# A change to a kernel

A Trainium2 kernel in raw Bass. Each change is traced through the code before it is run; then its result is given, and at the end why.

## The inputs

The reference program's inputs, by name, type and shape:

~~~text
L0_attn_x: float32 [2, 1024, 256]
L0_attn_norm_w: float32 [256]
L0_attn_norm_b: float32 [256]
L0_attn_x_proj_w: float32 [256, 256]
L0_attn_dt_proj_w: float32 [256, 128]
L0_attn_dt_proj_b: float32 [256]
L0_attn_A_log: float32 [256, 64]
L0_attn_D_param: float32 [256]
L0_attn_out_proj_w: float32 [256, 256]
L0_ffn_gate_w: float32 [64, 256]
L0_ffn_gate_bias: float32 [64]
L0_ffn_w_up_shared: float32 [256, 512]
L0_ffn_w_down_shared: float32 [512, 256]
L0_ffn_w1_experts: float32 [64, 256, 128]
L0_ffn_w2_experts: float32 [64, 128, 256]
~~~

## The kernel

This version passes the check below. Parts that the changes do not touch are left out, as marked.

~~~python
import numpy as np
import concourse.bass as bass
from concourse import mybir
from contextlib import ExitStack
P = 128
T = 2048
NBATCH = 2
L = T // NBATCH
D = 256
N = 64
RANK = 128
PERIOD = 64
EXPERTS, TOPK, GROUPS, TOPG = 64, 6, 8, 4
INTER, SHARED = 128, 512
SCALE = 2.5
EPS = 1e-5
BIG = 1e30
TT = T // P
BLK = 8
CH = D // BLK
PAIRS = CH // 2
SL = NBATCH * PAIRS
GRP = 8
PRE = 1
NPRE = PRE * SL
LATE = (BLK - 1) * SL + 3
MPI = 15
MBUF = 3
NPAIR = MPI * (BLK - 1 - PRE)
NMT = 2 * NPAIR
NXT = NMT + 4
DLEAD, GLEAD = 2, 3
YSTEP = (0, 3, 6, 8, 10, 12, 14, 16, 16)
assert LATE == (BLK - 1) * SL + GLEAD and NMT >= (T * TOPK + EXPERTS * (P - 1)) // P
PARTS = 3
PLOAD = 16 * (2 * PARTS + 1)
RING = 12
def state_space_and_experts(nc, x, xprojT, dtT, vecs, A_l, outT, gateT, gbias, w_up, w_down, w_exp, out):
    f32, bf16 = mybir.dt.float32, mybir.dt.bfloat16
    i32, u32 = mybir.dt.int32, mybir.dt.uint32
    ALU, ACT, AX = mybir.AluOpType, mybir.ActivationFunctionType, mybir.AxisListType
    ctx = ExitStack()
    with ctx:
        def sb(name, shape, dt=f32):
            return ctx.enter_context(nc.sbuf_tensor(name, shape, dt))
        def sem(name):
            return ctx.enter_context(nc.semaphore(name))
        parts_d = nc.dram_tensor("parts_d", (2, PARTS, D + CH, T), bf16, kind="Internal").ap()
        xg_d = nc.dram_tensor("xg_d", (NXT * P, D), f32, kind="Internal").ap()
        xs_d = nc.dram_tensor("xs_d", (T, D), f32, kind="Internal").ap()
        yg_d = nc.dram_tensor("yg_d", (NMT * P, D), f32, kind="Internal").ap()
        ys_d = nc.dram_tensor("ys_d", (D, NBATCH, L), f32, kind="Internal").ap()
        map_d = nc.dram_tensor("map_d", (2 * P, 1), u32, kind="Internal").ap()
        X = sb("X", [P, TT, D])
        XN = sb("XN", [P, TT, D])
# ... lines 56 to 61 left out
        Aneg = sb("Aneg", [P, P + PAIRS])
        Acur = sb("Acur", [P, NBATCH, PAIRS])
        B2 = sb("B2", [P, T])
        CB = sb("CB", [P, NBATCH, PERIOD, 32])
        H = sb("H", [P, 2 * GRP, L])
        U = sb("U", [P, 4, L])
        GS = sb("GS", [P, 2, L])
        PD = sb("PD", [PARTS * CH, NBATCH, L], bf16)
        PG = sb("PG", [PARTS * CH, NBATCH, L], bf16)
        sel = sb("sel", [PARTS * CH, PAIRS, P], bf16)
        YS = sb("YS", [P, 2, P])
        XG = sb("XG", [P, MBUF, 2, D])
        WE = sb("WE", [P, MBUF, 2, 2 * INTER + D])
        W1 = WE[:, :, :, 0:2 * INTER].rearrange("p a u (k i) -> p a u k i", k=2)
        W2 = WE[:, :, :, 2 * INTER:]
        XT = sb("XT", [P, 2, 2, P])
        RL = sb("RL", [P, 2, P])
        AS = sb("AS", [P, 2, P])
        YO = sb("YO", [P, MBUF, 2, D])
        ps = ctx.enter_context(nc.psum_tensor("ps", [P, 8, 512], f32))
# ... lines 82 to 90 left out
        dtg = H[:, 11:13, :]
# ... lines 92 to 95 left out
        wup = WE[:, 0, :, :]
# ... lines 97 to 105 left out
        OH = [H[:, 8 + k // 2, k % 2 * 512:(k % 2 + 1) * 512].bitcast(bf16) for k in range(TOPK)]
# ... lines 107 to 130 left out
        xs_stored = sem("xs_stored")
        zeros_stored = sem("zeros_stored")
        zero_set = sem("zero_set")
        consts = sem("consts")
# ... lines 135 to 153 left out
        parts_stored = sem("parts_stored")
# ... lines 155 to 162 left out
        pchain = sem("pchain")
        aneg_ready = sem("aneg_ready")
        dt_bcast = sem("dt_bcast")
        g_bcast = sem("g_bcast")
        a_ready = sem("a_ready")
        g_used = sem("g_used")
        u_pool = sem("u_pool")
        scan_done = sem("scan_done")
# ... lines 171 to 173 left out
        moe_xT = sem("moe_xT")
        moe_L1 = sem("moe_L1")
        moe_relu = sem("moe_relu")
        moe_sq = sem("moe_sq")
        moe_L2 = sem("moe_L2")
        moe_out = sem("moe_out")
# ... lines 180 to 187 left out
        s_parts = [sem(f"parts_loaded{b}") for b in range(2)]
        s_ys = [sem(f"y_stored{b}") for b in range(2)]
        s_mx = [sem(f"moe_loaded{b}") for b in range(MBUF)]
        s_mo = [sem(f"moe_stored{b}") for b in range(MBUF)]
# ... lines 192 to 194 left out
        def row(n):
            return WE[:, n % RING // 4, n % 4 // 2, n % 2 * D:(n % 2 + 1) * D]
        def at_least_0(value):
            return max(value, 0) if isinstance(value, int) else value
        def vector_tile(i):
            return i < NPRE or i >= LATE or i % 4 == 3
        def on_gpsimd(it, c):
            return not vector_tile(it * SL + c) if isinstance(it, int) else c % 4 != 3
        def by_gpsimd(it, c):
            if isinstance(it, int):
                return sum(not vector_tile(i) for i in range(it * SL + c))
            return (it - PRE) * (SL // 4 * 3) + c // 4 * 3 + min(c % 4, 3)
        def gs_slot(it, c):
            return by_gpsimd(it if isinstance(it, int) else PRE, c) % 2
        def two_g(it, c):
            return isinstance(it, int) and (it * SL + c < NPRE or it * SL + c >= LATE)
        def a_tile(c):
            return ps[:, 2 * (c % 2):2 * (c % 2) + 2, :].rearrange("p a c -> p (a c)")
        def beyond(it, c):
            return isinstance(it, int) and it * SL + c >= BLK * SL
        block = ctx.enter_context(nc.Block())
        JOBS = ([("xnT", q, "act") for q in range(8)] + [("logit", q, "act") for q in range(2)]
# ... lines 217 to 219 left out
        JN = {(k, q): n for n, (k, q, _) in enumerate(JOBS)}
        def job_bank(n):
            return n % 8 if n < 32 else 2 + (n - 32) % 6
        assert JN["dpre", 3] == 25 and JN["dt", 0] == 32
        SH_CUT = (14, 28, 2 * TT)
        STORED = [0, 6, 12, 24]
        def evac_no(n):
            return sum(1 for _, _, c in JOBS[:n + 1] if c == JOBS[n][2])
        @block.sync
        def _(sp):
# ... lines 230 to 253 left out
            def load_parts(block_no, b):
                sp.dma_start(Acur[:, b, :], Aneg[:, bass.ds(block_no * PAIRS, PAIRS)]).then_inc(s_parts[b], 16)
                for kind, dst in ((0, PD), (1, PG)):
                    for a in range(PARTS):
                        sp.dma_start(dst[a * CH:(a + 1) * CH, b, :],
                                     parts_d[kind, a, bass.ds(block_no * CH, CH), b * L:(b + 1) * L])\
                            .then_inc(s_parts[b], 16)
            for q in range(4):
# ... lines 262 to 265 left out
                if q == 2:
                    sp.wait_ge(parts_stored, 16 * STORED[2])
                    sp.wait_ge(aneg_ready, 2)
                    load_parts(0, 0)
                for kind in range(2):
                    sp.wait_ge(split_ready, 2 * q + kind + 1)
                    for a in range(PARTS):
                        src = (prt[:, kind, :] if a == 2 else prt3[:, 2 * kind + a, :])
                        sp.dma_start(parts_d[kind, a, h * P:(h + 1) * P, b * L:(b + 1) * L], src)\
                            .then_inc(parts_stored, 16)
                        if h == 1:
                            sp.dma_start(parts_d[kind, a, D:D + CH, b * L:(b + 1) * L], src[0:CH, :])\
                                .then_inc(parts_stored, 16)
            sp.wait_ge(parts_stored, 16 * (24 + 12))
            def load_expert(m, par):
                sp.dma_start(XG[:, par, :, :],
                             xg_d[bass.ds(m * 2 * P, 2 * P), :].rearrange("(u p) d -> p u d", p=P))\
                    .then_inc(s_mx[par], 16)
                for u in range(2):
                    e = sp.value_load(emap[0:1, bass.ds(m * 2 + u, 1)], min_val=0, max_val=EXPERTS - 1)
                    sp.dma_start(WE[:, par, u, :],
                                 w_exp[bass.ds(e, 1)].rearrange("e p n -> (e p) n")).then_inc(s_mx[par], 16)
            def store_group(F, blk, s):
                par = s // GRP % 2
                sp.wait_ge(y_evac, F + 1)
                b, half = (s // PAIRS), (s // GRP) % 2
                for d2 in range(2):
                    dst = ys_d.rearrange("(k w g q) b (r c) -> k w b q r g c", k=BLK, w=2, q=2, r=PERIOD)
                    dst = dst[bass.ds(blk, 1), half, b, d2].rearrange("k r g c -> (k r) g c")
                    src = YS[d2:P - 1 + d2:2, par, :].rearrange("r (g c) -> r g c", g=GRP)
                    sp.dma_start(dst, src).then_inc(s_ys[par], 16)
            def body(it, moe):
                for s in range(SL):
                    if s % PAIRS == 0:
                        if not beyond(it, s + PAIRS):
                            sp.wait_ge(scan_done, it * SL + s)
                            load_parts(it + s // PAIRS, 1 - s // PAIRS)
                    j = s // 2
                    if moe and s % 2 == 0 and j < MPI:
                        m = (it - PRE) * MPI + j
                        sp.wait_ge(moe_L2, m + 1)
                        load_expert(m + 2, (j + 2) % MBUF)
                    if s % GRP == GRP - 1:
                        F = it * 4 + s // GRP - 1
                        if not (isinstance(F, int) and F < 0):
                            ps_, pblk = ((s - GRP), it) if s >= GRP else (s - GRP + SL, it - 1)
                            store_group(F, pblk, ps_)
                    if moe and s % 2 == 1 and 1 <= j <= MPI:
                        sp.wait_ge(moe_out, (it - PRE) * MPI + j + 2)
                        sp.dma_start(yg_d[bass.ds(((it - PRE) * MPI + j - 1) * 2 * P, 2 * P), :]
                                     .rearrange("(u p) d -> p u d", p=P),
                                     YO[:, (j - 1) % MBUF, :, :]).then_inc(s_mo[(j - 1) % MBUF], 16)
# ... lines 318 to 345 left out
            sp.wait_ge(s_parts[0], PLOAD * BLK)
        @block.gpsimd
        def _(pool):
# ... lines 349 to 354 left out
            pool.wait_ge(pchain, 2)
            for a in range(PARTS):
                pool.wait_ge(consts, a + 1)
                v = sel[a * CH:(a + 1) * CH, :, :].rearrange("p j (h n) -> p j h n", h=2)
                nc.gpsimd.affine_select(out=v, in_=v, compare_op=ALU.not_equal, fill=1.0, base=0,
                                        pattern=[[-2, PAIRS], [-1, 2], [0, N]], channel_multiplier=1)\
                    .then_inc(consts, 1)
            pool.wait_ge(consts, 4)
# ... lines 363 to 381 left out
            def scatter(k, t):
                pool.indirect_dma_start(xg_d, bass.IndirectOffsetOnAxis(ap=slot[:, k, t:t + 1].bitcast(u32), axis=0),
                                        XN[:, t, :], None).then_inc(scattered, 16)
            def body(it):
                for s in range(SL):
                    c = s + GLEAD
                    if not beyond(it, c) and on_gpsimd(it, c):
                        pool.wait_ge(g_used, 2 * (it * SL + c) + 2)
                        pool.wait_ge(scan_done, it * SL + c - 3)
                        b = c // PAIRS % NBATCH
                        nc.gpsimd.tensor_tensor(U[:, c % 4, :], GS[:, gs_slot(it, c), :], B2[:, b * L:(b + 1) * L],
                                                ALU.mult).then_inc(u_pool, 1)
            def add_shared(first, last):
                for t in range(first, last):
                    pool.wait_ge(sh_copied, t + 1)
                    nc.gpsimd.tensor_tensor(X[:, t, :], shared_out[t % 2], X[:, t, :], ALU.add).then_inc(sh_ready, 1)
# ... lines 398 to 422 left out
        def _(act):
# ... lines 424 to 471 left out
            def decay(it, c):
                b, pair = c // PAIRS % NBATCH, c % PAIRS
                if pair == 0:
                    act.wait_ge(s_parts[b], (it + c // SL + 1) * PLOAD)
                act.wait_ge(dt_bcast, it * SL + c + 1)
                nc.scalar.activation(a_tile(c), a_tile(c), ACT.Exp, scale=Acur[:, b, pair:pair + 1]).then_inc(a_ready, 1)
            def copy_g(it, c, k):
                act.wait_ge(g_bcast, 2 * (it * SL + c) + k + 1)
                if k == 0:
                    act.wait_ge(u_pool, by_gpsimd(it, c) + 1)
                nc.scalar.copy(GS[:, gs_slot(it, c), 512 * k:512 * k + 512], ps[:, 4, :]).then_inc(g_used, 1)
            def evac_group(F, par):
                if isinstance(F, int) and F < 0:
                    return
                act.wait_ge(y_filled, F + 1)
                act.wait_ge(s_ys[par], at_least_0((F - par) * 16))
                nc.scalar.copy(YS[:, par, :], ps[:, 7, 0:P]).then_inc(y_evac, 1)
            def body(it, moe):
                for s in range(SL):
                    j, c = s // 2, s + GLEAD
                    m = (it - PRE) * MPI + j
                    if not beyond(it, s + DLEAD):
                        decay(it, s + DLEAD)
                    if moe and s % 2 == 0 and j < MPI:
                        act.wait_ge(moe_T, m + 1)
                        nc.scalar.copy(XT[:, :, :, :].rearrange("p u k t -> p (u k t)"), ps[:, 6, :]).then_inc(moe_xT, 1)
                    if moe and s % 2 == 1 and j < MPI:
                        act.wait_ge(moe_L1, m + 1)
                        nc.scalar.activation(RL[:, :, :], ps[:, 5, 0:2 * P].rearrange("p (u t) -> p u t", u=2), ACT.Relu)\
                            .then_inc(moe_relu, 1)
                    copies = not beyond(it, c) and on_gpsimd(it, c)
                    if copies:
                        copy_g(it, c, 0)
                    if moe and s % 2 == 0 and 1 <= j <= MPI:
                        act.wait_ge(moe_L2, m + 1)
                        act.wait_ge(s_mo[(j - 1) % MBUF], (it - PRE) * (16 * MPI // MBUF) + (j - 1) // MBUF * 16 + 16)
                        nc.scalar.copy(YO[:, (j - 1) % MBUF, :, :].rearrange("p u d -> p (u d)"), ps[:, 6, :])\
                            .then_inc(moe_out, 1)
                    if copies:
                        copy_g(it, c, 1)
                    if s % GRP == GRP - 1:
                        evac_group(it * 4 + s // GRP - 1, (s // GRP - 1) % 2)
# ... lines 514 to 522 left out
        def _(dve):
            count = [0]
            def link(ins):
                count[0] += 1
                ins.then_inc(chain, 1)
                dve.wait_ge(chain, count[0])
            V = nc.vector
# ... lines 530 to 555 left out
            dve.wait_ge(consts, 9)
# ... lines 557 to 663 left out
            for q in range(4):
# ... lines 665 to 678 left out
                V.tensor_tensor(dtg[:, 1, :], dtg[:, 0, :], xn2T[:, h, b * L:(b + 1) * L], ALU.mult)\
# ... lines 680 to 692 left out
            def product(it, c):
                b, i = c // PAIRS % NBATCH, it * SL + c
                dve.wait_ge(scan_done, at_least_0(i - 3))
                if two_g(it, c):
                    dve.wait_ge(g_bcast, 2 * i + 2)
                    V.tensor_tensor(U[:, c % 4, :].rearrange("p (a c) -> p a c", a=2), ps[:, 4:6, :],
                                    B2[:, b * L:(b + 1) * L].rearrange("p (a c) -> p a c", a=2), ALU.mult)\
                        .then_inc(g_used, 2)
                else:
                    for k in range(2):
                        dve.wait_ge(g_bcast, 2 * i + k + 1)
                        V.tensor_tensor(U[:, c % 4, 512 * k:512 * k + 512], ps[:, 4, :],
                                        B2[:, b * L + 512 * k:b * L + 512 * k + 512], ALU.mult).then_inc(g_used, 1)
            def scan(it, s):
                i = it * SL + s
                if isinstance(it, int) and i == GRP:
                    dve.wait_ge(parts_stored, 16 * (24 + 12))
                if s % GRP == 0:
                    dve.wait_ge(y_filled, at_least_0(it * 4 + s // GRP - 1))
                if on_gpsimd(it, s):
                    dve.wait_ge(u_pool, by_gpsimd(it, s) + 3)
                else:
                    dve.wait_ge(g_used, 2 * i + 2)
                dve.wait_ge(a_ready, i + 1)
                V.tensor_tensor_scan(H[:, (s // GRP % 2) * GRP + s % GRP, :],
                                     a_tile(s), U[:, s % 4, :], 0.0, ALU.mult, ALU.add).then_inc(scan_done, 1)
            def body(it, moe):
                for s in range(SL):
                    scan(it, s)
                    j, c = s // 2, s + GLEAD
                    if moe and s % 2 == 0 and 1 <= j <= MPI:
                        dve.wait_ge(moe_relu, (it - PRE) * MPI + j)
                        V.tensor_tensor(AS[:, :, :], RL[:, :, :], ps[:, 5, 0:2 * P].rearrange("p (u t) -> p u t", u=2),
                                        ALU.mult).then_inc(moe_sq, 1)
                    if not beyond(it, c) and not on_gpsimd(it, c):
                        product(it, c)
                    if isinstance(it, int) and it == BLK - 1 and s >= 1:
                        for n in range(TT * TOPK * (s - 1) // (SL - 1), TT * TOPK * s // (SL - 1)):
                            combine(n)
            def combine(n):
                t, k = n // TOPK, n % TOPK
                dve.wait_ge(s_g[n % RING], 16 * (n // RING + 1))
                if n:
                    dve.wait_ge(comb, n)
                else:
                    dve.wait_ge(x_again, 16)
                V.scalar_tensor_tensor(XN[:, t, :], row(n), wn[:, t, k:k + 1], XN[:, t, :], ALU.mult, ALU.add)\
                    .then_inc(comb, 1)
            for c in range(GLEAD):
                product(0, c)
# ... lines 743 to 764 left out
        def _(pe):
# ... lines 766 to 786 left out
            for n, (kind, q, _) in enumerate(JOBS):
# ... lines 788 to 835 left out
                else:
                    if q == 0:
                        pe.wait_ge(oh_ready, TOPK)
                        pe.wait_ge(consts, 9)
# ... lines 840 to 845 left out
            def y_rows(F, s, first, last):
                b = s // PAIRS
                hb = H[:, (s // GRP % 2) * GRP:(s // GRP % 2) * GRP + GRP, :]\
                    .rearrange("p g (c r) -> p g c r", r=PERIOD)
                if first == 0:
                    pe.wait_ge(scan_done, (F + 1) * GRP)
                    pe.wait_ge(y_evac, F)
                for i in range(first, last):
                    for j in range(4):
                        o = ps[32 * j:32 * j + 32, 7, 0:P].rearrange("p (g c) -> p g c", g=GRP)
                        ins = mm(o, CB[:, b, 16 * j + i, :], hb[:, :, :, 16 * j + i], start=(i == 0), stop=(i == 15))
                if last == 16:
                    ins.then_inc(y_filled, 1)
            def bcast_dt(it, c):
                b, pair = c // PAIRS % NBATCH, c % PAIRS
                if pair == 0:
                    pe.wait_ge(s_parts[b], (it + c // SL + 1) * PLOAD)
                pe.wait_ge(scan_done, at_least_0(it * SL + c - 1))
                for k in range(2):
                    ins = mm(ps[:, 2 * (c % 2) + k, :], sel[:, pair, :], PD[:, b, 512 * k:512 * k + 512],
                             start=True, stop=True)
                ins.then_inc(dt_bcast, 1)
            def bcast_g(it, c, halves):
                b, pair = c // PAIRS % NBATCH, c % PAIRS
                if pair == 0 and halves[0] == 0:
                    pe.wait_ge(s_parts[b], (it + c // SL + 1) * PLOAD)
                if isinstance(it, int) and it * SL + c == LATE:
                    pe.wait_ge(moe_sq, NPAIR)
                for k in halves:
                    if k == 0 or not two_g(it, c):
                        pe.wait_ge(g_used, 2 * (it * SL + c) + k)
                    mm(ps[:, 4 + k if two_g(it, c) else 4, :], sel[:, pair, :], PG[:, b, 512 * k:512 * k + 512],
                       start=True, stop=True).then_inc(g_bcast, 1)
            def body(it, moe):
                for s in range(SL):
                    j, c = s // 2, s + GLEAD
                    m = (it - PRE) * MPI + j
                    par = j % MBUF
                    if not beyond(it, s + DLEAD):
                        bcast_dt(it, s + DLEAD)
                    if moe and s % 2 == 0 and j < MPI:
                        pe.wait_ge(s_mx[par], (m - par) * 16 + 48)
                        pe.wait_ge(moe_out, m + 1)
                        for n in range(4):
                            ins = nc.tensor.transpose(ps[:, 6, n * P:(n + 1) * P],
                                                      XG[:, par, n // 2, n % 2 * P:(n % 2 + 1) * P], ident[:, :])
                        ins.then_inc(moe_T, 1)
                    if moe and s % 2 == 1 and j < MPI:
                        pe.wait_ge(moe_xT, m + 1)
                        for u in range(2):
                            for k in range(2):
                                ins = mm(ps[:, 5, u * P:(u + 1) * P], W1[:, par, u, k, :], XT[:, u, k, :],
                                         start=(k == 0), stop=(k == 1))
                        ins.then_inc(moe_L1, 1)
                    F = it * 4 + s // GRP - 1
                    if not (isinstance(F, int) and F < 0) and s % GRP < GRP - 1:
                        y_rows(F, (s // GRP * GRP - GRP) % SL, YSTEP[s % GRP], YSTEP[s % GRP + 1])
                    if not beyond(it, c):
                        bcast_g(it, c, (0, 1) if two_g(it, c) else (0,))
                    if moe and s % 2 == 0 and 1 <= j <= MPI:
                        pe.wait_ge(moe_sq, m)
                        if j < MPI:
                            pe.wait_ge(moe_xT, m + 1)
                        for u in range(2):
                            ins = mm(ps[:, 6, u * D:(u + 1) * D], AS[:, u, :], W2[:, (j - 1) % MBUF, u, :],
                                     start=True, stop=True)
                        ins.then_inc(moe_L2, 1)
                    if not beyond(it, c) and not two_g(it, c):
                        bcast_g(it, c, (1,))
            for c in range(GLEAD):
                bcast_g(0, c, (0, 1))
            for c in range(DLEAD):
                bcast_dt(0, c)
            for it in range(PRE):
# ... lines 920 to 924 left out
            pe.wait_ge(g_used, 2 * BLK * SL)
# ... lines 926 to 934 left out
def kernel(**inputs):
# ... lines 936 to 940 left out
    def rows(m):
        return m.reshape(2, P, -1).transpose(1, 0, 2)
# ... lines 943 to 958 left out
    args = [nc.dram_tensor(k, v.shape, mybir.dt.from_np(v.dtype), kind="ExternalInput").ap() for k, v in arrays.items()]
    args.append(nc.dram_tensor("out_dram", (T, D), mybir.dt.float32, kind="ExternalOutput").ap())
# ... lines 961 to 964 left out
~~~

## The check

Each version is built for the chip and then run in the instruction-level simulator with its race detector on. The run must end, and the outputs must be finite and agree with the reference within bounds. A version can fail by a data race, a semaphore race, a deadlock, NaN or inf, wrong values, a read of memory that it has not written, or a refusal by the build. The simulator fills memory that was never written with NaN and refuses most reads of bytes that still belong to an earlier tile.

## Change 1, to the kernel above

~~~diff
--- before.py
+++ after.py
@@ -23,17 +23,22 @@
 GRP = 8
 PRE = 1
 NPRE = PRE * SL
-LATE = (BLK - 1) * SL + 3
+LATE = (BLK - 1) * SL + 8
+COMB = 9
 MPI = 15
 MBUF = 3
 NPAIR = MPI * (BLK - 1 - PRE)
 NMT = 2 * NPAIR
 NXT = NMT + 4
-DLEAD, GLEAD = 2, 3
+DLEAD, GLEAD, ULEAD = 2, 4, 3
+SUB = 4
+NPK = 4
+NGS = 6
+GSLEAD = 8
 YSTEP = (0, 3, 6, 8, 10, 12, 14, 16, 16)
-assert LATE == (BLK - 1) * SL + GLEAD and NMT >= (T * TOPK + EXPERTS * (P - 1)) // P
+assert LATE == (BLK - 1) * SL + GSLEAD and NMT >= (T * TOPK + EXPERTS * (P - 1)) // P
 PARTS = 3
-PLOAD = 16 * (2 * PARTS + 1)
+ROWS = PARTS * 2 * SUB
 RING = 12
 def state_space_and_experts(nc, x, xprojT, dtT, vecs, A_l, outT, gateT, gbias, w_up, w_down, w_exp, out):
     f32, bf16 = mybir.dt.float32, mybir.dt.bfloat16
@@ -45,10 +50,11 @@
             return ctx.enter_context(nc.sbuf_tensor(name, shape, dt))
         def sem(name):
             return ctx.enter_context(nc.semaphore(name))
-        parts_d = nc.dram_tensor("parts_d", (2, PARTS, D + CH, T), bf16, kind="Internal").ap()
+        parts_d = nc.dram_tensor("parts_d", (2, PARTS, D, T), bf16, kind="Internal").ap()
         xg_d = nc.dram_tensor("xg_d", (NXT * P, D), f32, kind="Internal").ap()
         xs_d = nc.dram_tensor("xs_d", (T, D), f32, kind="Internal").ap()
         yg_d = nc.dram_tensor("yg_d", (NMT * P, D), f32, kind="Internal").ap()
+        g_d = nc.dram_tensor("g_d", (D, NBATCH, L), f32, kind="Internal").ap()
         ys_d = nc.dram_tensor("ys_d", (D, NBATCH, L), f32, kind="Internal").ap()
         map_d = nc.dram_tensor("map_d", (2 * P, 1), u32, kind="Internal").ap()
         X = sb("X", [P, TT, D])
@@ -66,9 +72,8 @@
         H = sb("H", [P, 2 * GRP, L])
         U = sb("U", [P, 4, L])
         GS = sb("GS", [P, 2, L])
-        PD = sb("PD", [PARTS * CH, NBATCH, L], bf16)
-        PG = sb("PG", [PARTS * CH, NBATCH, L], bf16)
-        sel = sb("sel", [PARTS * CH, PAIRS, P], bf16)
+        PK = sb("PK", [P, NPK, 512], bf16)
+        sel = sb("sel", [P, SUB, P], bf16)
         YS = sb("YS", [P, 2, P])
         XG = sb("XG", [P, MBUF, 2, D])
         WE = sb("WE", [P, MBUF, 2, 2 * INTER + D])
@@ -93,6 +98,7 @@
         prt = H[:, 15, :].bitcast(bf16).rearrange("p (a t) -> p a t", a=2)
         XN2 = H[:, 8:12, :].rearrange("p a (b c) -> p (a b) c", c=D)
         prt3 = GS[:, :, :].rearrange("p a t -> p (a t)").bitcast(bf16).rearrange("p (a t) -> p a t", a=4)
+        gslot = [X[:, 4 * n:4 * n + 4, :].rearrange("p a d -> p (a d)") for n in range(4)] + [GS[:, 0, :], GS[:, 1, :]]
         wup = WE[:, 0, :, :]
         wdn = WE[:, 1, :, :].rearrange("p u (k m) -> p (u k) m", k=2)
         hid = [WE[:, 2, 0, :], WE[:, 2, 1, :], XG[:, 0, :, :].rearrange("p u d -> p (u d)"),
@@ -185,7 +191,11 @@
         fin_free = sem("fin_free")
         comb = sem("comb")
         out_ready = sem("out_ready")
-        s_parts = [sem(f"parts_loaded{b}") for b in range(2)]
+        s_acur = [sem(f"decay_rates_loaded{b}") for b in range(2)]
+        s_pk = [sem(f"parts_loaded{n}") for n in range(NPK)]
+        s_gs = [sem(f"g_rows_loaded{n}") for n in range(NGS)]
+        g_stored = sem("g_stored")
+        sel_ready = sem("sel_ready")
         s_ys = [sem(f"y_stored{b}") for b in range(2)]
         s_mx = [sem(f"moe_loaded{b}") for b in range(MBUF)]
         s_mo = [sem(f"moe_stored{b}") for b in range(MBUF)]
@@ -204,10 +214,16 @@
             if isinstance(it, int):
                 return sum(not vector_tile(i) for i in range(it * SL + c))
             return (it - PRE) * (SL // 4 * 3) + c // 4 * 3 + min(c % 4, 3)
+        def by_vector(it, c):
+            if isinstance(it, int):
+                return sum(vector_tile(i) for i in range(it * SL + c))
+            return NPRE + (it - PRE) * (SL // 4) + c // 4
         def gs_slot(it, c):
-            return by_gpsimd(it if isinstance(it, int) else PRE, c) % 2
+            return by_gpsimd(it if isinstance(it, int) else PRE, c) % NGS
         def two_g(it, c):
             return isinstance(it, int) and (it * SL + c < NPRE or it * SL + c >= LATE)
+        def half_g(it, c):
+            return not two_g(it, c) and not on_gpsimd(it, c)
         def a_tile(c):
             return ps[:, 2 * (c % 2):2 * (c % 2) + 2, :].rearrange("p a c -> p (a c)")
         def beyond(it, c):
@@ -222,7 +238,7 @@
             return n % 8 if n < 32 else 2 + (n - 32) % 6
         assert JN["dpre", 3] == 25 and JN["dt", 0] == 32
         SH_CUT = (14, 28, 2 * TT)
-        STORED = [0, 6, 12, 24]
+        STORED = [0, 6, 12, 18]
         def evac_no(n):
             return sum(1 for _, _, c in JOBS[:n + 1] if c == JOBS[n][2])
         @block.sync
@@ -251,13 +267,21 @@
             sp.wait_ge(map_stored, 32)
             sp.dma_start(emap[:, :], map_d.rearrange("a b -> b a")).then_inc(map_loaded, 16)
             sp.wait_ge(map_loaded, 16)
-            def load_parts(block_no, b):
-                sp.dma_start(Acur[:, b, :], Aneg[:, bass.ds(block_no * PAIRS, PAIRS)]).then_inc(s_parts[b], 16)
-                for kind, dst in ((0, PD), (1, PG)):
-                    for a in range(PARTS):
-                        sp.dma_start(dst[a * CH:(a + 1) * CH, b, :],
-                                     parts_d[kind, a, bass.ds(block_no * CH, CH), b * L:(b + 1) * L])\
-                            .then_inc(s_parts[b], 16)
+            def load_rates(block_no, b):
+                sp.dma_start(Acur[:, b, :], Aneg[:, bass.ds(block_no * PAIRS, PAIRS)]).then_inc(s_acur[b], 16)
+            def load_sub(block_no, q):
+                b, ch = q // (PAIRS // SUB), q % (PAIRS // SUB) * 2 * SUB
+                for g in range(4):
+                    t0 = b * L + 512 * (g % 2)
+                    sp.dma_start(PK[32 * g:32 * g + ROWS, q % NPK, :],
+                                 parts_d[g // 2, :, bass.ds(block_no * CH + ch, 2 * SUB), t0:t0 + 512])\
+                        .then_inc(s_pk[q % NPK], 16)
+            def load_g(block_no, c, slot_no):
+                b, pair = c // PAIRS % NBATCH, c % PAIRS
+                for d2 in (1, 0):
+                    sp.dma_start(gslot[slot_no][d2 * N:(d2 + 1) * N, :],
+                                 g_d[bass.ds(block_no * CH + 2 * pair + d2, 1), b, :].broadcast_to((N, L)))\
+                        .then_inc(s_gs[slot_no], 16)
             for q in range(4):
                 h, b = q // 2, q % 2
                 if q == 3:
@@ -266,17 +290,20 @@
                 if q == 2:
                     sp.wait_ge(parts_stored, 16 * STORED[2])
                     sp.wait_ge(aneg_ready, 2)
-                    load_parts(0, 0)
+                    load_rates(0, 0)
+                    for n in range(NPK - 1):
+                        load_sub(0, n)
                 for kind in range(2):
                     sp.wait_ge(split_ready, 2 * q + kind + 1)
                     for a in range(PARTS):
                         src = (prt[:, kind, :] if a == 2 else prt3[:, 2 * kind + a, :])
                         sp.dma_start(parts_d[kind, a, h * P:(h + 1) * P, b * L:(b + 1) * L], src)\
                             .then_inc(parts_stored, 16)
-                        if h == 1:
-                            sp.dma_start(parts_d[kind, a, D:D + CH, b * L:(b + 1) * L], src[0:CH, :])\
-                                .then_inc(parts_stored, 16)
-            sp.wait_ge(parts_stored, 16 * (24 + 12))
+                    if kind == 1:
+                        sp.dma_start(g_d[h * P:(h + 1) * P, b, :], dtg[:, 1, :]).then_inc(g_stored, 16)
+            sp.wait_ge(parts_stored, 16 * 24)
+            sp.wait_ge(g_stored, 16 * 4)
+            sp.wait_ge(xs_stored, 16)
             def load_expert(m, par):
                 sp.dma_start(XG[:, par, :, :],
                              xg_d[bass.ds(m * 2 * P, 2 * P), :].rearrange("(u p) d -> p u d", p=P))\
@@ -299,22 +326,36 @@
                     if s % PAIRS == 0:
                         if not beyond(it, s + PAIRS):
                             sp.wait_ge(scan_done, it * SL + s)
-                            load_parts(it + s // PAIRS, 1 - s // PAIRS)
-                    j = s // 2
-                    if moe and s % 2 == 0 and j < MPI:
-                        m = (it - PRE) * MPI + j
-                        sp.wait_ge(moe_L2, m + 1)
-                        load_expert(m + 2, (j + 2) % MBUF)
+                            load_rates(it + s // PAIRS, 1 - s // PAIRS)
+                    if s % SUB == 0:
+                        q = s // SUB + NPK - 1
+                        if not beyond(it, q * SUB):
+                            sp.wait_ge(dt_bcast, at_least_0(it * SL + (q - NPK + 1) * SUB))
+                            load_sub(it + q // (SL // SUB), q % (SL // SUB))
+                    c = s + GSLEAD
+                    if not beyond(it, c) and on_gpsimd(it, c):
+                        n = by_gpsimd(it, c)
+                        sp.wait_ge(xs_stored, 16)
+                        if not isinstance(n, int) or n >= NGS:
+                            sp.wait_ge(u_pool, n - (NGS - 3))
+                        load_g(it + c // SL, c % SL, gs_slot(it, c))
                     if s % GRP == GRP - 1:
                         F = it * 4 + s // GRP - 1
                         if not (isinstance(F, int) and F < 0):
                             ps_, pblk = ((s - GRP), it) if s >= GRP else (s - GRP + SL, it - 1)
                             store_group(F, pblk, ps_)
-                    if moe and s % 2 == 1 and 1 <= j <= MPI:
-                        sp.wait_ge(moe_out, (it - PRE) * MPI + j + 2)
-                        sp.dma_start(yg_d[bass.ds(((it - PRE) * MPI + j - 1) * 2 * P, 2 * P), :]
-                                     .rearrange("(u p) d -> p u d", p=P),
-                                     YO[:, (j - 1) % MBUF, :, :]).then_inc(s_mo[(j - 1) % MBUF], 16)
+                    if moe:
+                        j = (s - 1) // 2
+                        if s % 2 == 1 and j < MPI:
+                            m = (it - PRE) * MPI + j
+                            sp.wait_ge(moe_L2, m + 1)
+                            load_expert(m + 2, (j + 2) % MBUF)
+                        j = s // 2 - 2 if s % 2 == 0 else MPI - 1 if s == SL - 1 else -1
+                        if j >= 0:
+                            m = (it - PRE) * MPI + j
+                            sp.wait_ge(moe_out, m + 3)
+                            sp.dma_start(yg_d[bass.ds(m * 2 * P, 2 * P), :].rearrange("(u p) d -> p u d", p=P),
+                                         YO[:, j % MBUF, :, :]).then_inc(s_mo[j % MBUF], 16)
             for it in range(PRE):
                 body(it, False)
             sp.wait_ge(scattered, 16 * TT * TOPK)
@@ -343,7 +384,6 @@
             for par in range(MBUF):
                 sp.wait_ge(s_mo[par], 16 * (NPAIR // MBUF + 1))
                 sp.wait_ge(s_mx[par], 48 * len(range(par, NPAIR + MBUF - 1, MBUF)))
-            sp.wait_ge(s_parts[0], PLOAD * BLK)
         @block.gpsimd
         def _(pool):
             nc.gpsimd.memset(CB[:, :, :, :], 0.0).then_inc(zero_set, 1)
@@ -352,14 +392,6 @@
             pool.wait_ge(pchain, 1)
             nc.gpsimd.affine_select(out=ident[:, :], in_=ident[:, :], compare_op=ALU.not_equal, fill=1.0,
                                     base=0, pattern=[[-1, P]], channel_multiplier=1).then_inc(consts, 1)
-            pool.wait_ge(pchain, 2)
-            for a in range(PARTS):
-                pool.wait_ge(consts, a + 1)
-                v = sel[a * CH:(a + 1) * CH, :, :].rearrange("p j (h n) -> p j h n", h=2)
-                nc.gpsimd.affine_select(out=v, in_=v, compare_op=ALU.not_equal, fill=1.0, base=0,
-                                        pattern=[[-2, PAIRS], [-1, 2], [0, N]], channel_multiplier=1)\
-                    .then_inc(consts, 1)
-            pool.wait_ge(consts, 4)
             nc.gpsimd.memset(tri, 1.0).then_inc(pchain, 1)
             nc.gpsimd.memset(ltri, 1.0).then_inc(pchain, 1)
             nc.gpsimd.memset(onesb, 1.0).then_inc(consts, 1)
@@ -379,6 +411,15 @@
                 .then_inc(consts, 1)
             nc.gpsimd.affine_select(out=ltri, in_=ltri, compare_op=ALU.is_gt, fill=0.0, base=0,
                                     pattern=[[1, P]], channel_multiplier=-1).then_inc(consts, 1)
+            pool.wait_ge(consts, 6)
+            for a in range(PARTS):
+                for g in range(4):
+                    pool.wait_ge(sel_ready, 4 * a + g)
+                    v = sel[32 * g:32 * g + 32, :, :].rearrange("p j (h n) -> p j h n", h=2)
+                    nc.gpsimd.affine_select(out=v, in_=v, compare_op=ALU.not_equal, fill=1.0, base=-2 * SUB * a,
+                                            pattern=[[-2, SUB], [-1, 2], [0, N]], channel_multiplier=1)\
+                        .then_inc(sel_ready, 1)
+            pool.wait_ge(sel_ready, 4 * PARTS)
             def scatter(k, t):
                 pool.indirect_dma_start(xg_d, bass.IndirectOffsetOnAxis(ap=slot[:, k, t:t + 1].bitcast(u32), axis=0),
                                         XN[:, t, :], None).then_inc(scattered, 16)
@@ -386,10 +427,10 @@
                 for s in range(SL):
                     c = s + GLEAD
                     if not beyond(it, c) and on_gpsimd(it, c):
-                        pool.wait_ge(g_used, 2 * (it * SL + c) + 2)
+                        pool.wait_ge(s_gs[gs_slot(it, c)], (by_gpsimd(it, c) - gs_slot(it, c)) * 32 // NGS + 32)
                         pool.wait_ge(scan_done, it * SL + c - 3)
                         b = c // PAIRS % NBATCH
-                        nc.gpsimd.tensor_tensor(U[:, c % 4, :], GS[:, gs_slot(it, c), :], B2[:, b * L:(b + 1) * L],
+                        nc.gpsimd.tensor_tensor(U[:, c % 4, :], gslot[gs_slot(it, c)], B2[:, b * L:(b + 1) * L],
                                                 ALU.mult).then_inc(u_pool, 1)
             def add_shared(first, last):
                 for t in range(first, last):
@@ -472,14 +513,9 @@
             def decay(it, c):
                 b, pair = c // PAIRS % NBATCH, c % PAIRS
                 if pair == 0:
-                    act.wait_ge(s_parts[b], (it + c // SL + 1) * PLOAD)
+                    act.wait_ge(s_acur[b], (it + c // SL + 1) * 16)
                 act.wait_ge(dt_bcast, it * SL + c + 1)
                 nc.scalar.activation(a_tile(c), a_tile(c), ACT.Exp, scale=Acur[:, b, pair:pair + 1]).then_inc(a_ready, 1)
-            def copy_g(it, c, k):
-                act.wait_ge(g_bcast, 2 * (it * SL + c) + k + 1)
-                if k == 0:
-                    act.wait_ge(u_pool, by_gpsimd(it, c) + 1)
-                nc.scalar.copy(GS[:, gs_slot(it, c), 512 * k:512 * k + 512], ps[:, 4, :]).then_inc(g_used, 1)
             def evac_group(F, par):
                 if isinstance(F, int) and F < 0:
                     return
@@ -488,27 +524,25 @@
                 nc.scalar.copy(YS[:, par, :], ps[:, 7, 0:P]).then_inc(y_evac, 1)
             def body(it, moe):
                 for s in range(SL):
-                    j, c = s // 2, s + GLEAD
-                    m = (it - PRE) * MPI + j
                     if not beyond(it, s + DLEAD):
                         decay(it, s + DLEAD)
+                    j = s // 2
+                    m = (it - PRE) * MPI + j
+                    if moe and s % 2 == 0 and 1 <= j <= MPI:
+                        act.wait_ge(moe_L1, m)
+                        nc.scalar.activation(RL[:, :, :], ps[:, 4, 0:2 * P].rearrange("p (u t) -> p u t", u=2), ACT.Relu)\
+                            .then_inc(moe_relu, 1)
+                        act.wait_ge(moe_relu, m)
+                        act.wait_ge(moe_L2, m)
+                        nc.scalar.activation(AS[:, :, :], RL[:, :, :], ACT.Square).then_inc(moe_sq, 1)
                     if moe and s % 2 == 0 and j < MPI:
                         act.wait_ge(moe_T, m + 1)
                         nc.scalar.copy(XT[:, :, :, :].rearrange("p u k t -> p (u k t)"), ps[:, 6, :]).then_inc(moe_xT, 1)
-                    if moe and s % 2 == 1 and j < MPI:
-                        act.wait_ge(moe_L1, m + 1)
-                        nc.scalar.activation(RL[:, :, :], ps[:, 5, 0:2 * P].rearrange("p (u t) -> p u t", u=2), ACT.Relu)\
-                            .then_inc(moe_relu, 1)
-                    copies = not beyond(it, c) and on_gpsimd(it, c)
-                    if copies:
-                        copy_g(it, c, 0)
-                    if moe and s % 2 == 0 and 1 <= j <= MPI:
+                    if moe and s % 2 == 1 and 1 <= j <= MPI:
                         act.wait_ge(moe_L2, m + 1)
                         act.wait_ge(s_mo[(j - 1) % MBUF], (it - PRE) * (16 * MPI // MBUF) + (j - 1) // MBUF * 16 + 16)
                         nc.scalar.copy(YO[:, (j - 1) % MBUF, :, :].rearrange("p u d -> p (u d)"), ps[:, 6, :])\
                             .then_inc(moe_out, 1)
-                    if copies:
-                        copy_g(it, c, 1)
                     if s % GRP == GRP - 1:
                         evac_group(it * 4 + s // GRP - 1, (s // GRP - 1) % 2)
             for c in range(DLEAD):
@@ -553,7 +587,7 @@
             layernorm(XN, XN2, 1)
             dve.wait_ge(act_evac, evac_no(JN["logit", 1]))
             dve.wait_ge(bias_in, 16)
-            dve.wait_ge(consts, 9)
+            dve.wait_ge(consts, 6)
             t8 = lambda a: a.rearrange("p (g e) -> p g e", e=8)
             t64 = lambda a: a.rearrange("p (t e) -> p t e", e=EXPERTS)
             g1, g2, g3, gs, pen = (small[:, 128 * n:128 * n + 128] for n in range(5))
@@ -676,6 +710,7 @@
                 link(V.tensor_tensor(l_t, l_t, u_t, ALU.subtract))
                 V.scalar_tensor_tensor(dtg[:, 0, :], z_t, 0.0, l_t, ALU.max, ALU.add).then_inc(dt_ready_p, 1)
                 dve.wait_ge(dt_ready_p, 2 * q + 1)
+                dve.wait_ge(g_stored, 16 * q)
                 V.tensor_tensor(dtg[:, 1, :], dtg[:, 0, :], xn2T[:, h, b * L:(b + 1) * L], ALU.mult)\
                     .then_inc(dt_ready_p, 1)
                 for kind in range(2):
@@ -690,44 +725,40 @@
                         .then_inc(split_ready, 1)
             dve.wait_ge(split_ready, 8)
             dve.wait_ge(slots_ready, 1)
-            def product(it, c):
-                b, i = c // PAIRS % NBATCH, it * SL + c
-                dve.wait_ge(scan_done, at_least_0(i - 3))
+            def product(it, c, k):
+                b, v = c // PAIRS % NBATCH, by_vector(it, c)
                 if two_g(it, c):
-                    dve.wait_ge(g_bcast, 2 * i + 2)
+                    dve.wait_ge(g_bcast, 2 * v + 2)
                     V.tensor_tensor(U[:, c % 4, :].rearrange("p (a c) -> p a c", a=2), ps[:, 4:6, :],
                                     B2[:, b * L:(b + 1) * L].rearrange("p (a c) -> p a c", a=2), ALU.mult)\
                         .then_inc(g_used, 2)
                 else:
-                    for k in range(2):
-                        dve.wait_ge(g_bcast, 2 * i + k + 1)
-                        V.tensor_tensor(U[:, c % 4, 512 * k:512 * k + 512], ps[:, 4, :],
-                                        B2[:, b * L + 512 * k:b * L + 512 * k + 512], ALU.mult).then_inc(g_used, 1)
+                    dve.wait_ge(g_bcast, 2 * v + k + 1)
+                    V.tensor_tensor(U[:, c % 4, 512 * k:512 * k + 512], ps[:, 5, :],
+                                    B2[:, b * L + 512 * k:b * L + 512 * k + 512], ALU.mult).then_inc(g_used, 1)
             def scan(it, s):
                 i = it * SL + s
                 if isinstance(it, int) and i == GRP:
-                    dve.wait_ge(parts_stored, 16 * (24 + 12))
+                    dve.wait_ge(parts_stored, 16 * 24)
+                    dve.wait_ge(g_stored, 16 * 4)
                 if s % GRP == 0:
                     dve.wait_ge(y_filled, at_least_0(it * 4 + s // GRP - 1))
                 if on_gpsimd(it, s):
                     dve.wait_ge(u_pool, by_gpsimd(it, s) + 3)
                 else:
-                    dve.wait_ge(g_used, 2 * i + 2)
+                    dve.wait_ge(g_used, 2 * by_vector(it, s) + 2)
                 dve.wait_ge(a_ready, i + 1)
                 V.tensor_tensor_scan(H[:, (s // GRP % 2) * GRP + s % GRP, :],
                                      a_tile(s), U[:, s % 4, :], 0.0, ALU.mult, ALU.add).then_inc(scan_done, 1)
             def body(it, moe):
                 for s in range(SL):
                     scan(it, s)
-                    j, c = s // 2, s + GLEAD
-                    if moe and s % 2 == 0 and 1 <= j <= MPI:
-                        dve.wait_ge(moe_relu, (it - PRE) * MPI + j)
-                        V.tensor_tensor(AS[:, :, :], RL[:, :, :], ps[:, 5, 0:2 * P].rearrange("p (u t) -> p u t", u=2),
-                                        ALU.mult).then_inc(moe_sq, 1)
-                    if not beyond(it, c) and not on_gpsimd(it, c):
-                        product(it, c)
-                    if isinstance(it, int) and it == BLK - 1 and s >= 1:
-                        for n in range(TT * TOPK * (s - 1) // (SL - 1), TT * TOPK * s // (SL - 1)):
+                    if not beyond(it, s + ULEAD - 1) and half_g(it, s + ULEAD - 1):
+                        product(it, s + ULEAD - 1, 1)
+                    if not beyond(it, s + ULEAD) and not on_gpsimd(it, s + ULEAD):
+                        product(it, s + ULEAD, 0)
+                    if isinstance(it, int) and it == BLK - 1 and s >= COMB:
+                        for n in range(TT * TOPK * (s - COMB) // (SL - COMB), TT * TOPK * (s - COMB + 1) // (SL - COMB)):
                             combine(n)
             def combine(n):
                 t, k = n // TOPK, n % TOPK
@@ -738,8 +769,8 @@
                     dve.wait_ge(x_again, 16)
                 V.scalar_tensor_tensor(XN[:, t, :], row(n), wn[:, t, k:k + 1], XN[:, t, :], ALU.mult, ALU.add)\
                     .then_inc(comb, 1)
-            for c in range(GLEAD):
-                product(0, c)
+            for c in range(ULEAD):
+                product(0, c, 0)
             for it in range(PRE):
                 body(it, False)
             with dve.Fori(PRE, BLK - 1) as it:
@@ -836,7 +867,7 @@
                 else:
                     if q == 0:
                         pe.wait_ge(oh_ready, TOPK)
-                        pe.wait_ge(consts, 9)
+                        pe.wait_ge(consts, 6)
                     for k in range(TOPK):
                         ins = mm(bank, ltri if q < 2 else onesb, OH[k][:, 512 * (q % 2):512 * (q % 2) + 512],
                                  start=(k == 0), stop=(k == TOPK - 1))
@@ -856,73 +887,78 @@
                         ins = mm(o, CB[:, b, 16 * j + i, :], hb[:, :, :, 16 * j + i], start=(i == 0), stop=(i == 15))
                 if last == 16:
                     ins.then_inc(y_filled, 1)
+            def parts_for(it, c):
+                q = c // SUB
+                pe.wait_ge(s_pk[q % NPK], (it * (SL // SUB // NPK) + q // NPK + 1) * 64)
+            def spread(g, c, bank):
+                return mm(ps[:, bank, :], sel[32 * g:32 * g + ROWS, c % SUB, :],
+                          PK[32 * g:32 * g + ROWS, c // SUB % NPK, :], start=True, stop=True)
             def bcast_dt(it, c):
-                b, pair = c // PAIRS % NBATCH, c % PAIRS
-                if pair == 0:
-                    pe.wait_ge(s_parts[b], (it + c // SL + 1) * PLOAD)
+                parts_for(it, c)
                 pe.wait_ge(scan_done, at_least_0(it * SL + c - 1))
-                for k in range(2):
-                    ins = mm(ps[:, 2 * (c % 2) + k, :], sel[:, pair, :], PD[:, b, 512 * k:512 * k + 512],
-                             start=True, stop=True)
-                ins.then_inc(dt_bcast, 1)
-            def bcast_g(it, c, halves):
-                b, pair = c // PAIRS % NBATCH, c % PAIRS
-                if pair == 0 and halves[0] == 0:
-                    pe.wait_ge(s_parts[b], (it + c // SL + 1) * PLOAD)
+                spread(0, c, 2 * (c % 2))
+                spread(1, c, 2 * (c % 2) + 1).then_inc(dt_bcast, 1)
+            def bcast_g(it, c, k):
+                v = by_vector(it, c)
+                parts_for(it, c)
                 if isinstance(it, int) and it * SL + c == LATE:
-                    pe.wait_ge(moe_sq, NPAIR)
-                for k in halves:
-                    if k == 0 or not two_g(it, c):
-                        pe.wait_ge(g_used, 2 * (it * SL + c) + k)
-                    mm(ps[:, 4 + k if two_g(it, c) else 4, :], sel[:, pair, :], PG[:, b, 512 * k:512 * k + 512],
-                       start=True, stop=True).then_inc(g_bcast, 1)
+                    pe.wait_ge(moe_relu, NPAIR)
+                if two_g(it, c):
+                    pe.wait_ge(g_used, 2 * v)
+                    spread(2, c, 4)
+                    spread(3, c, 5).then_inc(g_bcast, 2)
+                else:
+                    pe.wait_ge(g_used, 2 * v + k)
+                    spread(2 + k, c, 5).then_inc(g_bcast, 1)
             def body(it, moe):
                 for s in range(SL):
-                    j, c = s // 2, s + GLEAD
+                    j = s // 2
                     m = (it - PRE) * MPI + j
                     par = j % MBUF
                     if not beyond(it, s + DLEAD):
                         bcast_dt(it, s + DLEAD)
+                    if moe and s % 2 == 0 and 1 <= j <= MPI:
+                        pe.wait_ge(moe_xT, m)
+                        pe.wait_ge(moe_relu, at_least_0(m - 1))
+                        for u in range(2):
+                            for k in range(2):
+                                ins = mm(ps[:, 4, u * P:(u + 1) * P], W1[:, (j - 1) % MBUF, u, k, :], XT[:, u, k, :],
+                                         start=(k == 0), stop=(k == 1))
+                        ins.then_inc(moe_L1, 1)
+                    if moe and s % 2 == 1 and 1 <= j <= MPI:
+                        pe.wait_ge(moe_sq, m)
+                        pe.wait_ge(moe_xT, m + (j < MPI))
+                        for u in range(2):
+                            ins = mm(ps[:, 6, u * D:(u + 1) * D], AS[:, u, :], W2[:, (j - 1) % MBUF, u, :],
+                                     start=True, stop=True)
+                        ins.then_inc(moe_L2, 1)
+                    F = it * 4 + s // GRP - 1
+                    if not (isinstance(F, int) and F < 0) and s % GRP < GRP - 1:
+                        y_rows(F, (s // GRP * GRP - GRP) % SL, YSTEP[s % GRP], YSTEP[s % GRP + 1])
                     if moe and s % 2 == 0 and j < MPI:
                         pe.wait_ge(s_mx[par], (m - par) * 16 + 48)
-                        pe.wait_ge(moe_out, m + 1)
+                        pe.wait_ge(moe_out, m + 1 + (j == 0))
                         for n in range(4):
                             ins = nc.tensor.transpose(ps[:, 6, n * P:(n + 1) * P],
                                                       XG[:, par, n // 2, n % 2 * P:(n % 2 + 1) * P], ident[:, :])
                         ins.then_inc(moe_T, 1)
-                    if moe and s % 2 == 1 and j < MPI:
-                        pe.wait_ge(moe_xT, m + 1)
-                        for u in range(2):
-                            for k in range(2):
-                                ins = mm(ps[:, 5, u * P:(u + 1) * P], W1[:, par, u, k, :], XT[:, u, k, :],
-                                         start=(k == 0), stop=(k == 1))
-                        ins.then_inc(moe_L1, 1)
-                    F = it * 4 + s // GRP - 1
-                    if not (isinstance(F, int) and F < 0) and s % GRP < GRP - 1:
-                        y_rows(F, (s // GRP * GRP - GRP) % SL, YSTEP[s % GRP], YSTEP[s % GRP + 1])
-                    if not beyond(it, c):
-                        bcast_g(it, c, (0, 1) if two_g(it, c) else (0,))
-                    if moe and s % 2 == 0 and 1 <= j <= MPI:
-                        pe.wait_ge(moe_sq, m)
-                        if j < MPI:
-                            pe.wait_ge(moe_xT, m + 1)
-                        for u in range(2):
-                            ins = mm(ps[:, 6, u * D:(u + 1) * D], AS[:, u, :], W2[:, (j - 1) % MBUF, u, :],
-                                     start=True, stop=True)
-                        ins.then_inc(moe_L2, 1)
-                    if not beyond(it, c) and not two_g(it, c):
-                        bcast_g(it, c, (1,))
-            for c in range(GLEAD):
-                bcast_g(0, c, (0, 1))
+                    if not beyond(it, s + GLEAD - 1) and half_g(it, s + GLEAD - 1):
+                        bcast_g(it, s + GLEAD - 1, 1)
+                    if not beyond(it, s + GLEAD) and not on_gpsimd(it, s + GLEAD):
+                        bcast_g(it, s + GLEAD, 0)
+            pe.wait_ge(sel_ready, 12)
+            bcast_g(0, 0, 0)
             for c in range(DLEAD):
                 bcast_dt(0, c)
+            for c in range(1, GLEAD):
+                bcast_g(0, c, 0)
             for it in range(PRE):
                 body(it, False)
             with pe.Fori(PRE, BLK - 1) as it:
                 body(it, True)
             body(BLK - 1, False)
             y_rows(BLK * 4 - 1, SL - GRP, 0, 16)
-            pe.wait_ge(g_used, 2 * BLK * SL)
+            pe.wait_ge(g_used, 2 * by_vector(BLK, 0))
             pe.wait_ge(wend_in, 16)
             pe.wait_ge(z2_ready, 4)
             for t in range(TT):
~~~

### Trace

1. Hunks in order.
   - Constants: LATE moves to 232, GLEAD to 4; ULEAD, SUB, NPK, NGS and GSLEAD are new.
   - DRAM: `parts_d` loses its padding; `g_d` is new.
   - SBUF: PD and PG become PK; `sel` shrinks; `gslot` aliases X and GS.
   - Semaphores: `s_acur`, `s_pk`, `s_gs`, `g_stored`, `sel_ready`.
   - SP: new loads, and expert loads and stores move.
   - Pool: `sel` is rebuilt; products read `gslot`.
   - ACT: `copy_g` goes; Relu reads bank 4; Square writes AS.
   - DVE: products split into halves; Square leaves; combine starts at step 9.
   - PE: `spread`, new order, L1 in bank 4, half products in bank 5.

2. Does `sel` match PK? One load writes rows `32*g:32*g+24` in order (part, channel), 3 x 8. The fill condition is p = 8a + 2j + h, with j < 4, h < 2. Part a, channel 2j+h is at row 8a+2j+h, so three parts sum into half h. Unused rows 24..31 are not read. Starts 0/32/64/96 are the row tiles that the Trainium skill (TensorE) allows. Space shrinks: PD plus PG took 8 KiB per partition, PK takes 4, and `sel` falls from 4 to 1.

3. Is `sel` zeroed before the selects? `pool.wait_ge(pchain, 2)` is gone. Its memset and the later pchain waits are partly left out. `pool.wait_ge(consts, 6)` asks for 9 minus the three old increments, consistent on the printed lines. PE waits `sel_ready` 12.

4. PK reuse. At step s%4 == 0, q = s/4+3 overwrites the slot of tiles s-4..s-1 after `dt_bcast >= it*32+s`. PE issues both g halves of c at steps c-4 and c-3, and dt(c) at c-2. Matmuls complete in order, so dt(s-1) covers all readers. In the preamble g3 precedes dt3. Counts: four DMAs give 64; c = 35 has q = 8, slot 0, wait (2it+3)*64, the third load of that slot counted from block it. Block 7 is the largest index, so the padding is not missed.

5. Rates. Slot 0 gets 16 before the loop; step 16 loads block it+1. `(it + c // SL + 1) * 16` at c = 16 and c = 32 asks for the matching load.

6. `g_d` writes. The store follows `split_ready` 2q+2, hence dtg; DVE waits `g_stored` 16*q before rewriting it. `scan` at i = 8 waits 64 before H[8..15] changes. SP waits 64 before any load. Parts total 2*3*4 = 24.

7. `gslot` counts. First c = 32 at s = 24 gives n = 0. Slot n waits `u_pool >= n-3`. The scan's `by_gpsimd + 3` implies a starting value of 2, so n-3 means op n-6 is done. 24 per block divides by 6, so the symbolic slot equals the true one. The `s_gs` wait for n = 6 is 64, two loads of two DMAs. At it = 6, s = 31, c = 39 is tile 231, just below LATE.

8. Who else touches X? SP waits `xs_stored` 16 before its body. The issuer of that store is in left-out lines, as are the shared steps. An issuer later on SP would hang; nothing printed shows that. GS held `prt3`, whose stores are covered by `parts_stored` 384.

9. Vector products. The `scan_done` wait was removed. Product c writes U[c%4], last read by scan c-4. It waits g_bcast(c), issued at PE step c-4 after dt(c-2), which waits `scan_done >= c-3`, so scans 0..c-4 are complete. Ordered transitively.

10. Bank 5, middle trip c = 7. PE k0 at s = 3, DVE k0 at s = 4, PE k1 at s = 4 waiting 2v+1, DVE k1 at s = 5. v = NPRE+(it-1)*8+1. At c = 35 the integer count is 32, and the symbolic count for it = 1, c = 3 is also 32. At tile 232 PE waits 2v, met by DVE's second half of 231 at step 5, and scan 5 already has its dt. No cycle.

11. Row tiles sharing a bank. The Trainium skill (PSUM) warns that different row tiles must not write one bank together. spread(2) and spread(3) share bank 5 only with a g_used wait between; dt uses separate banks for rows 0 and 32; the two_g pair uses 4 and 5.

12. MoE. Bank 4: L1(m-1) waits `moe_relu >= m-1`; the first L1 follows g(35)'s wait for g_used 64, so two_g reads are over. LATE waits `moe_relu` NPAIR. Is RL overwritten while Square reads? Relu(m) needs L1(m), behind L2(m-1), which waits `moe_sq >= m`. AS is rewritten after `moe_L2 >= m`; with its initial 1 that covers L2(m-2). Bank 6: T(m) waits copies through m-2, and through m-1 at j = 0; L2(m-1) waits XT(m) while j < MPI.

13. SP order. Expert load m+2 at s = 2j+1 waits L2(m-1), issued by PE in that step. Store m at s = 2j+4 waits `moe_out` m+3, copied at ACT step 2j+3; j = 14 goes at s = 31. Each waits on work that needs no later SP step: T(m) uses the load issued four steps earlier.

14. PE preamble. dt(0) and dt(1) now precede the waits for products 0 and 1, which earlier ordered them behind DVE's preparation. Are banks 0..3 evacuated by then? Job evacuation after the last job is partly left out. The old first bcast_g already wrote banks 4 and 5 without a DVE wait, which suggests a guard but does not prove one for banks 2 and 3.

15. Builder questions. `(by_gpsimd - slot) * 32 // NGS` divides a loop expression, and one DMA pairs [24,512] with [3,8,512]. Element orders agree; the Trainium skill does not say whether the builder takes either form.

16. Combine. Steps 9..31 give 96*(s-9)//23 upward, ending at 96. Tile 231's last half precedes it.

17. Forecast: the printed protocols close, including the riskiest new access, DMA writes into X, held by `sp.wait_ge(xs_stored, 16)`. Remaining doubt lies with the early dt in banks 2 and 3 (a race) and the builder forms. A pass is expected.

Verdict before the run: it passes the check (chance of passing: 66 in 100).

### Result

The version passed the check.

## Why change 1 passed

A near version failed with a data race:

~~~text
RaceCondition: Serialization hazard (Pool instruction with Q7 core 2 reading SBUF partitions 32-47 then Pool instruction with Q7 core 0 reading SBUF partitions 32-47): the earlier instruction is Pool instruction #22 and engine Pool is only synchronized with Pool instructions through #11 when the current instruction issues; two Q7 cores both reading, or both writing, the same 16 SBUF partitions at the same time can corrupt data and hang the Pool engine (seen on trn2 hardware). Make the Pool engine wait for the earlier instruction's completion before it issues the current one.
Earlier instruction:
[cut]
~~~

From that version to this one (the hunks that bear on the fault; 6 others are left out):

~~~diff
--- before.py
+++ after.py
@@ -411,12 +412,13 @@
             nc.gpsimd.affine_select(out=ltri, in_=ltri, compare_op=ALU.is_gt, fill=0.0, base=0,
                                     pattern=[[1, P]], channel_multiplier=-1).then_inc(consts, 1)
-            pool.wait_ge(pchain, 2)
+            pool.wait_ge(consts, 6)
             for a in range(PARTS):
                 for g in range(4):
-                    pool.wait_ge(sel_ready, 4 * a)
+                    pool.wait_ge(sel_ready, 4 * a + g)
                     v = sel[32 * g:32 * g + 32, :, :].rearrange("p j (h n) -> p j h n", h=2)
                     nc.gpsimd.affine_select(out=v, in_=v, compare_op=ALU.not_equal, fill=1.0, base=-2 * SUB * a,
                                             pattern=[[-2, SUB], [-1, 2], [0, N]], channel_multiplier=1)\
                         .then_inc(sel_ready, 1)
+            pool.wait_ge(sel_ready, 4 * PARTS)
             def scatter(k, t):
                 pool.indirect_dma_start(xg_d, bass.IndirectOffsetOnAxis(ap=slot[:, k, t:t + 1].bitcast(u32), axis=0),
~~~

The riskiest place is the rebuilt `sel` block on Pool. Its operands start at partitions 0, 32, 64 and 96, and Q7 cores are counted from the operand's start, so the select with `g` = 1 has core 0 on partitions 32-47. A full-width Pool instruction has core 2 there. The deciding rule is the message's: two Q7 cores must not both read, or both write, the same 16 partitions at once. The Trainium skill (GPSIMD) adds that consecutive Pool instructions are no barrier between cores.

The near version reached its first selects after `pool.wait_ge(pchain, 2)` and `pool.wait_ge(sel_ready, 4 * a)`, neither of which covers the constant selects just before. The message names core 2, then core 0, on 32-47. The pair is likely the select with `in_=ltri` (#22) and the first `g` = 1 select. The `g` = 0 select cannot be #22, because it covers only partitions 0-31.

`pool.wait_ge(consts, 6)` now waits for all six constants, `ltri` included. `pool.wait_ge(sel_ready, 4 * PARTS)` likewise holds later Pool work until all twelve selects are done. The kernel before the change had `pool.wait_ge(consts, a + 1)` and `pool.wait_ge(consts, 4)` around its selects. Which of the new waits are each necessary is not run.

On a chip. No chip run of this version is shown, and a pass in the simulator leaves that open.

The trace in hindsight. The forecast was right, but no step tested the Q7-core hazard. Step 3 quoted the protecting line and closed it by count, "consistent on the printed lines".

Step 13, "the load issued four steps earlier", is false: `load_expert(m + 2, ...)` runs at s = 2j+1 and its transpose at 2j+4, so three steps, or five across a block edge. Its "issued by PE in that step" fails at j = 0: that L2 belongs to the previous block's step 31, or for m = 0 the initial count meets the wait.

Steps 3, 8 and 14 leaned on left-out lines. The pass settles, for the simulator, the xs_stored hang, the early dt in banks 2 and 3, and step 15's two builder forms.

To carry over. When Pool instructions start at a nonzero partition next to full-width ones, map Q7 cores from each operand's start, and check that a completion wait separates any two that put different cores on the same 16 partitions, at both ends of the block.
